# A change to a kernel

A Trainium2 kernel in raw Bass. Each change is traced through the code before it is run; then its result is given, and at the end why.

## The inputs

From the reference program:

~~~python
kernel_name = 'mk_adaln_d1_jaxref_r8_7c14a1'
~~~

The reference program's inputs, by name, type and shape:

~~~text
L0_attn_x: float32 [8, 512, 128]
L0_attn_A: float32 [64, 64]
L0_attn_Bw: float32 [64, 128]
L0_attn_Bb: float32 [64]
L0_attn_Cw: float32 [128, 64]
L0_attn_Cb: float32 [128]
L0_attn_Dw: float32 [128, 128]
L0_attn_Db: float32 [128]
L0_attn_W_ih: float32 [384, 128]
L0_attn_b_ih: float32 [384]
L0_attn_W_hh: float32 [384, 128]
L0_attn_b_hh: float32 [384]
L0_attn_proj_w: float32 [128, 128]
L0_attn_proj_b: float32 [128]
L0_attn_gate_w: float32 [2, 128]
L0_attn_gate_b: float32 [2]
L0_ffn_gate_w: float32 [8, 128]
L0_ffn_w1: float32 [8, 128, 512]
L0_ffn_b1: float32 [8, 512]
L0_ffn_w2: float32 [8, 512, 128]
L0_ffn_b2: float32 [8, 128]
L0_c: float32 [8, 128]
L0_wmod: float32 [128, 768]
~~~

## The kernel

This version passes the check below.

~~~python
import concourse.bass as bass
from concourse import mybir
from contextlib import ExitStack
F32 = mybir.dt.float32
BF16 = mybir.dt.bfloat16
ALU = mybir.AluOpType
ACT = mybir.ActivationFunctionType
AX = mybir.AxisListType
P = 128
B = 8
T = 16
NT = 32
SSM = 64
E = 8
FC = 4
EPS = 1e-5
ZS_COLS = 2 * B
BANK = 512
WIDE = 96
KB = 3
W_HH, W_IH, W_B, W_DG = 0, 3 * P, 6 * P, 7 * P
W_PROJ = W_DG + P + 2
W_ROUTE = W_PROJ + P
W_MOD = W_ROUTE + E
W_ALL = W_MOD + 6 * P
BI_OUT = 0
BI_B2 = BI_OUT + 2 * P + 2
BI_ALL = BI_B2 + E * P
CB_N, CB_IH, CB_HH = 0, 2, 5
CB_ALL = 8
C_ID, C_SCORE = 0, P
C_ALL = C_SCORE + E
Y_S, Y_G, Y_R = 0, P, P + 2
FFN0 = 10
SEED_STEPS = 6
BIAS_STEPS = 9
LOOP_FIRST, LOOP_TURNS = 4, 13
def adaln_kernel(nc, x, silu_in, weights, ssm_weights, w1, b1, w2, col_bias, bias_a, bias_b,
                 bias_const, const, out):
    ctx = ExitStack()
    with ctx:
        def sb(name, shape, dt=F32):
            return ctx.enter_context(nc.sbuf_tensor(name, shape, dt))
        def bank(name):
            return ctx.enter_context(nc.psum_tensor(name, [P, 512], F32))
        def sem(name):
            return ctx.enter_context(nc.semaphore(name))
        x_sb = sb("x_sb", [P, NT * P])
        w_sb = sb("w_sb", [P, W_ALL])
        ws_sb = sb("ws_sb", [SSM, SSM + P])
        w1_sb = sb("w1_sb", [P, E * FC * P])
        w2_sb = sb("w2_sb", [P, E * FC * P])
        b1_sb = sb("b1_sb", [P, E * FC])
        cb_sb = sb("cb_sb", [P, CB_ALL])
        gate_bias = sb("gate_bias", [P, 3])
        r_seed = sb("r_seed", [P, P])
        n_seed = sb("n_seed", [P, 2 * P])
        zs_seed = sb("zs_seed", [P, T * ZS_COLS])
        const_sb = sb("const_sb", [P, C_ALL])
        ba_sb = sb("ba_sb", [KB, BI_ALL])
        bb_sb = sb("bb_sb", [KB, BI_ALL])
        bc_sb = sb("bc_sb", [KB, KB])
        part_f = sb("part_f", [KB, BI_ALL])
        part_b = sb("part_b", [KB, BI_ALL], BF16)
        bias_bf = sb("bias_bf", [KB, BI_ALL], BF16)
        ones_bf = sb("ones_bf", [KB, P], BF16)
        ct_sb = sb("ct_sb", [P, B])
        ct_sig = sb("ct_sig", [P, B])
        ct_tok = sb("ct_tok", [P, P])
        mod = sb("mod", [P, 6 * P])
        mod_a = sb("mod_a", [P, 2 * P])
        mod_s = sb("mod_s", [P, 2 * P])
        h_hist = sb("h_hist", [P, 2, P])
        h_scan = sb("h_scan", [P, 2, 3 * WIDE])
        zeros = sb("zeros", [P, P])
        s_hist = sb("s_hist", [SSM, 2, P])
        r_fac = sb("r_fac", [P, 2, B, 2])
        z_fac = sb("z_fac", [P, 2, 2, B, 3])
        nhn = sb("nhn", [P, 2, B, 3])
        eps = sb("eps", [P, 1])
        half = sb("half", [P, 1])
        st1 = sb("st1", [P, 6])
        ve1 = sb("ve1", [P, 1])
        ve2 = sb("ve2", [P, 1])
        mv1 = sb("mv1", [P, 2])
        rs1 = sb("rs1", [P, 1])
        xn1 = sb("xn1", [P, P])
        xc1 = sb("xc1", [P, P])
        h1 = sb("h1", [P, P])
        h1T = sb("h1T", [P, 2, P])
        g_sb = sb("g_sb", [P, 2])
        yr_sb = sb("yr_sb", [P, P])
        mix = sb("mix", [P, P])
        mixg = sb("mixg", [P, P])
        x1_sb = sb("x1_sb", [P, 2, P])
        st2 = sb("st2", [P, 6])
        mv2 = sb("mv2", [P, 2])
        rs2 = sb("rs2", [P, 1])
        xn2 = sb("xn2", [P, P])
        xc2 = sb("xc2", [P, P])
        h2 = sb("h2", [P, P])
        h2T = sb("h2T", [P, 2, P])
        lmax = sb("lmax", [P, 1])
        ld = sb("ld", [P, E])
        sp = sb("sp", [P, E])
        sn = sb("sn", [P, E])
        rn = sb("rn", [P, E])
        ex = sb("ex", [P, E])
        esum = sb("esum", [P, 1])
        prob = sb("prob", [P, 1])
        score = sb("score", [P, E])
        top = sb("top", [P, 1])
        sel = sb("sel", [P, 2, E])
        hid_a = sb("hid_a", [P, 2, P])
        hid_b = sb("hid_b", [P, 2, P])
        acc = sb("acc", [P, 2, P])
        accg = sb("accg", [P, P])
        o_sb = sb("o_sb", [P, 2, P])
        nr_bank = [bank("nr_bank0"), bank("nr_bank1")]
        zs_bank = bank("zs_bank")
        hid_bank = [bank("hid_bank_a"), bank("hid_bank_b")]
        y_bank = [bank("y_bank0"), bank("y_bank1")]
        work = bank("work")
        c_loaded, s_loaded, m_loaded = sem("c_loaded"), sem("s_loaded"), sem("m_loaded")
        x0_loaded, w_loaded, x_loaded = sem("x0_loaded"), sem("w_loaded"), sem("x_loaded")
        w1_loaded, w2_loaded = sem("w1_loaded"), sem("w2_loaded")
        bias_step, ones_set = sem("bias_step"), sem("ones_set")
        ct_sig_done, ct_done, ct_ready = sem("ct_sig_done"), sem("ct_done"), sem("ct_ready")
        mod_filled, mod_copied, mod_step, mod_ready = (
            sem("mod_filled"), sem("mod_copied"), sem("mod_step"), sem("mod_ready"))
        state_zeroed, half_set, hist_ready = sem("state_zeroed"), sem("half_set"), sem("hist_ready")
        r_ready, z_ready, hn_ready = sem("r_ready"), sem("z_ready"), sem("hn_ready")
        sigr_ready, sig_ready = sem("sigr_ready"), sem("sig_ready")
        r_seeded, n_seeded, zs_seeded, seed_step = sem("r_seeded"), sem("n_seeded"), sem("zs_seeded"), sem("seed_step")
        pre_n_ready, hs_ready, tanh_ready, h_ready = (
            sem("pre_n_ready"), sem("hs_ready"), sem("tanh_ready"), sem("h_ready"))
        ve1_done, ve2_done, rs1_ready, rs2_ready = sem("ve1_done"), sem("ve2_done"), sem("rs1_ready"), sem("rs2_ready")
        ln1_step, ln1_ready, h1_step, h1_ready = sem("ln1_step"), sem("ln1_ready"), sem("h1_step"), sem("h1_ready")
        h1T_filled, h1T_ready = sem("h1T_filled"), sem("h1T_ready")
        y_filled, gates_ready, yr_ready, mix_ready = (
            sem("y_filled"), sem("gates_ready"), sem("yr_ready"), sem("mix_ready"))
        mixg_done, x1_ready, ln2_step, ln2_ready = sem("mixg_done"), sem("x1_ready"), sem("ln2_step"), sem("ln2_ready")
        h2_step, h2_ready, h2T_filled, h2T_ready = sem("h2_step"), sem("h2_ready"), sem("h2T_filled"), sem("h2T_ready")
        logits_filled, lmax_done, ld_ready, sp_ready = (
            sem("logits_filled"), sem("lmax_done"), sem("ld_ready"), sem("sp_ready"))
        route_step, prob_done, sel_ready = sem("route_step"), sem("prob_done"), sem("sel_ready")
        w1a_ready, w1b_ready, relu_a_ready, relu_b_ready = (
            sem("w1a_ready"), sem("w1b_ready"), sem("relu_a_ready"), sem("relu_b_ready"))
        w2_done, acc_done, accg_done, o_ready, stored = (
            sem("w2_done"), sem("acc_done"), sem("accg_done"), sem("o_ready"),
            [sem("stored0"), sem("stored1")])
        def ge(eng, s, n):
            if not isinstance(n, int) or n > 0:
                eng.wait_ge(s, n)
        def exists(tile):
            return not isinstance(tile, int) or 0 <= tile < NT
        def slots(eng, slot):
            for c in range(LOOP_FIRST):
                slot(c, c % 2, c // 2)
            with eng.Fori(0, LOOP_TURNS) as i:
                for q in range(2):
                    slot(i * 2 + (LOOP_FIRST + q), q, i + LOOP_FIRST // 2)
            for c in range(LOOP_FIRST + 2 * LOOP_TURNS, NT + 2):
                slot(c, c % 2, c // 2)
        def ffn_steps(c, q, t, lag):
            n = t - FFN0 - lag
            back = 0
            while n < 0:
                n += T
                back += 1
            return c - 1 - back, (q + 1 + back) % 2, n
        def tail(c, t):
            return isinstance(c, int) and c >= NT and (c, t) != (NT, 0)
        def hidden(block_b, c, t, s):
            banks = nr_bank if tail(c, t) and s % 2 else hid_bank
            return banks[block_b][:, 0:P]
        def prev(q, t):
            return (q, (t - 1) * B) if t else (1 - q, (T - 1) * B)
        def r_cols(q, t, width=B):
            return nr_bank[1 - q][:, 2 * P + t * B:2 * P + t * B + width]
        def n_pairs(q, t, width=B):
            return nr_bank[q][:, 2 * t * B:2 * (t * B + width)].rearrange("p (b k) -> p b k", k=2)
        def h_now(k, width=B):
            return h_scan[:, k, 0:3 * width].rearrange("p (b m) -> p b m", m=3)[:, :, 2]
        def z_cols(q, t, width=B):
            at = (q * T + t) * ZS_COLS
            return slice(at, min(at + width, BANK))
        def s_cols(q, t):
            at = (q * T + t) * ZS_COLS + B
            return slice(at, at + B)
        def zs_half(q):
            return zs_bank[:, q * T * ZS_COLS:(q + 1) * T * ZS_COLS]
        mod_sa, mod_ca, mod_ga, mod_sb, mod_cb, mod_gb = (mod[:, k * P:(k + 1) * P] for k in range(6))
        ident = const_sb[:, C_ID:C_ID + P]
        ones_tok = ones_bf[:, :]
        block = ctx.enter_context(nc.Block())
        @block.sync
        def _(eng):
            eng.dma_start(ct_sb[:, :], silu_in[:, :]).then_inc(c_loaded, 16)
            eng.dma_start(x_sb[:, 0:P], x[:, 0:P]).then_inc(x0_loaded, 16)
            eng.dma_start(const_sb[:, :], const[:, :]).then_inc(s_loaded, 16)
            eng.dma_start(ws_sb[:, :], ssm_weights[:, :]).then_inc(s_loaded, 16)
            eng.dma_start(cb_sb[:, :], col_bias[:, :]).then_inc(s_loaded, 16)
            eng.dma_start(b1_sb[:, :], b1[:, :]).then_inc(s_loaded, 16)
            eng.dma_start(x_sb[:, P:], x[:, P:]).then_inc(x_loaded, 16)
            eng.dma_start(w1_sb[:, :], w1[:, :]).then_inc(w1_loaded, 16)
            eng.dma_start(w2_sb[:, :], w2[:, :]).then_inc(w2_loaded, 16)
            def slot(c, q, pair):
                j = c - 2
                if exists(j):
                    ge(eng, o_ready, j + 1)
                    if isinstance(j, int):
                        dst = out[:, j * P:(j + 1) * P]
                    else:
                        dst = out[:, bass.ds(j * P, P)]
                    eng.dma_start(dst, o_sb[:, q, :]).then_inc(stored[q], 16)
            slots(eng, slot)
            for q in range(2):
                eng.wait_ge(stored[q], 16 * NT // 2)
        @block.gpsimd
        def _(eng):
            eng.memset(h_scan[:, :, :], 0.0).then_inc(state_zeroed, 1)
            eng.memset(nhn[:, :, :, :], 0.0).then_inc(state_zeroed, 1)
            eng.memset(r_fac[:, :, :, 0], 0.0).then_inc(state_zeroed, 1)
            eng.memset(z_fac[:, :, 0, :, 0], 0.0).then_inc(state_zeroed, 1)
            eng.memset(z_fac[:, :, 0, :, 1], -1.0).then_inc(state_zeroed, 1)
            eng.memset(s_hist[:, 1, (T - 1) * B:], 0.0).then_inc(state_zeroed, 1)
            eng.memset(zeros[:, :], 0.0).then_inc(half_set, 1)
            eng.memset(half[:, :], -0.5).then_inc(half_set, 1)
            eng.memset(eps[:, :], EPS).then_inc(half_set, 1)
            eng.wait_ge(half_set, 3)
            def rstd(j, mv, ve, rs, step, ve_done, rs_ready):
                ge(eng, step, 2 * j + 2)
                nc.gpsimd.tensor_tensor(ve[:, :], mv[:, 1:2], eps[:, :], ALU.add).then_inc(ve_done, 1)
                ge(eng, ve_done, j + 1)
                nc.gpsimd.tensor_tensor(rs[:, :], ve[:, :], half[:, :], ALU.pow).then_inc(rs_ready, 1)
            def pre_rstd(j):
                rstd(j, mv1, ve1, rs1, ln1_step, ve1_done, rs1_ready)
            def pre_modulate(j):
                ge(eng, ln1_ready, j + 1)
                ge(eng, h1T_filled, j)
                nc.gpsimd.tensor_tensor(xc1[:, :], xn1[:, :], mod_ca, ALU.mult).then_inc(h1_step, 1)
                ge(eng, h1_step, j + 1)
                nc.gpsimd.tensor_tensor(h1[:, :], xc1[:, :], mod_sa, ALU.add).then_inc(h1_ready, 1)
            def slot(c, q, pair):
                if exists(c + 1):
                    pre_rstd(c + 1)
                j = c - 1
                if exists(j):
                    ge(eng, mix_ready, j + 1)
                    nc.gpsimd.tensor_tensor(mixg[:, :], mix[:, :], mod_ga, ALU.mult).then_inc(mixg_done, 1)
                    ge(eng, mixg_done, j + 1)
                    xs = x_sb[:, j * P:(j + 1) * P] if isinstance(j, int) else x_sb[:, bass.ds(j * P, P)]
                    nc.gpsimd.tensor_tensor(x1_sb[:, 1 - q, :], mixg[:, :], xs, ALU.add).then_inc(x1_ready, 1)
                if exists(c + 1):
                    pre_modulate(c + 1)
                if exists(j):
                    rstd(j, mv2, ve2, rs2, ln2_step, ve2_done, rs2_ready)
                    ge(eng, ln2_ready, j + 1)
                    nc.gpsimd.tensor_tensor(xc2[:, :], xn2[:, :], mod_cb, ALU.mult).then_inc(h2_step, 1)
                    ge(eng, h2_step, j + 1)
                    nc.gpsimd.tensor_tensor(h2[:, :], xc2[:, :], mod_sb, ALU.add).then_inc(h2_ready, 1)
                j = c - 2
                if exists(j):
                    ge(eng, acc_done, E * (j + 1))
                    ge(eng, o_ready, j)
                    nc.gpsimd.tensor_tensor(accg[:, :], acc[:, q, :], mod_gb, ALU.mult).then_inc(accg_done, 1)
                    ge(eng, accg_done, j + 1)
                    ge(eng, stored[q], pair * 16 - 16)
                    nc.gpsimd.tensor_tensor(o_sb[:, q, :], accg[:, :], x1_sb[:, q, :], ALU.add).then_inc(o_ready, 1)
            pre_rstd(0)
            eng.wait_ge(mod_ready, 1)
            pre_modulate(0)
            slots(eng, slot)
        @block.scalar
        def _(eng):
            eng.dma_start(w_sb[:, W_MOD:], weights[:, W_MOD:]).then_inc(m_loaded, 16)
            eng.dma_start(ba_sb[:, :], bias_a[:, :]).then_inc(w_loaded, 16)
            eng.dma_start(bb_sb[:, :], bias_b[:, :]).then_inc(w_loaded, 16)
            eng.dma_start(bc_sb[:, :], bias_const[:, :]).then_inc(w_loaded, 16)
            eng.dma_start(w_sb[:, 0:W_MOD], weights[:, 0:W_MOD]).then_inc(w_loaded, 16)
            eng.wait_ge(c_loaded, 16)
            nc.scalar.activation(ct_sig[:, :], ct_sb[:, :], ACT.Sigmoid).then_inc(ct_sig_done, 1)
            for k in range(2):
                eng.wait_ge(mod_filled, k + 1)
                nc.scalar.copy(mod[:, k * 3 * P:(k + 1) * 3 * P],
                               nr_bank[k][:, 0:3 * P]).then_inc(mod_copied, 1)
            def pre_transposed(j, q):
                ge(eng, h1T_filled, j + 1)
                nc.scalar.copy(h1T[:, q, :], work[:, 0:P]).then_inc(h1T_ready, 1)
            def seed_r(q):
                nc.scalar.copy(r_cols(q, 0, P), r_seed[:, :]).then_inc(r_seeded, 1)
            def slot(c, q, pair):
                for t in range(T):
                    g = c * T + t
                    if exists(c):
                        ge(eng, r_ready, g + 1)
                        nc.scalar.activation(r_fac[:, t % 2, :, 1], r_cols(q, t),
                                             ACT.Sigmoid).then_inc(sigr_ready, 1)
                        ge(eng, z_ready, g + 1)
                        nc.scalar.activation(z_fac[:, t % 2, :, :, 2],
                                             zs_bank[:, z_cols(q, t, ZS_COLS)].rearrange("p (g b) -> p g b", b=B),
                                             ACT.Sigmoid).then_inc(sig_ready, 1)
                        ge(eng, pre_n_ready, g + 1)
                        nc.scalar.activation(nhn[:, t % 2, :, 0:3:2],
                                             n_pairs(q, t)[:, :, 1:2].to_broadcast([P, B, 2]),
                                             ACT.Tanh).then_inc(tanh_ready, 1)
                        if t == 3 and exists(c + 1):
                            seed_r(1 - q)
                    j, jq, s = ffn_steps(c, q, t, 0)
                    if exists(j):
                        ge(eng, w1a_ready, j * T + s + 1)
                        u = s // 2 * FC + s % 2 * 2
                        nc.scalar.activation(hid_a[:, s % 2, :], hidden(0, c, t, s), ACT.Relu,
                                             bias=b1_sb[:, u:u + 1]).then_inc(relu_a_ready, 1)
                    if exists(c + 1):
                        if t == 7:
                            pre_transposed(c + 1, 1 - q)
                    j = c - 1
                    if exists(j):
                        if t == 2:
                            ge(eng, y_filled, j + 1)
                            nc.scalar.activation(g_sb[:, :], work[:, Y_G:Y_G + 2], ACT.Sigmoid).then_inc(gates_ready, 1)
                            ge(eng, gates_ready, j + 1)
                            nc.scalar.activation(yr_sb[:, :], work[:, Y_R:Y_R + P], ACT.Copy,
                                                 scale=g_sb[:, 1:2]).then_inc(yr_ready, 1)
                        if t == 9:
                            ge(eng, h2T_filled, j + 1)
                            nc.scalar.copy(h2T[:, 1 - q, :], work[:, 0:P]).then_inc(h2T_ready, 1)
                        if t == 12:
                            ge(eng, ld_ready, j + 1)
                            ge(eng, sel_ready, j)
                            nc.scalar.activation(sp[:, :], ld[:, :], ACT.Sigmoid).then_inc(sp_ready, 1)
                            nc.scalar.activation(sn[:, :], ld[:, :], ACT.Sigmoid, scale=-1.0).then_inc(sp_ready, 1)
            eng.wait_ge(seed_step, SEED_STEPS)
            eng.wait_ge(mod_copied, 2)
            seed_r(0)
            pre_transposed(0, 0)
            slots(eng, slot)
        @block.vector
        def _(eng):
            eng.wait_ge(ct_sig_done, 1)
            nc.vector.tensor_tensor(ct_sig[:, :], ct_sig[:, :], ct_sb[:, :], ALU.mult).then_inc(ct_done, 1)
            eng.wait_ge(ct_done, 1)
            nc.vector.tensor_copy(ct_tok[:, :].rearrange("p (t b) -> p t b", b=B),
                                  ct_sig[:, :].unsqueeze(1).to_broadcast([P, T, B])).then_inc(ct_ready, 1)
            def layer_norm(j, xs, st, mv, rs, xn, step, rs_ready, ready, part):
                if part == 0:
                    nc.vector.bn_stats(st[:, :], xs).then_inc(step, 1)
                if part == 1:
                    if isinstance(j, int):
                        ge(eng, step, 2 * j + 1)
                    nc.vector.bn_aggr(mv[:, :], st[:, :]).then_inc(step, 1)
                if part == 2:
                    ge(eng, rs_ready, j + 1)
                    nc.vector.tensor_scalar(xn[:, :], xs, mv[:, 0:1], rs[:, 0:1],
                                            ALU.subtract, ALU.mult).then_inc(ready, 1)
            def pre(j, part):
                xs = x_sb[:, j * P:(j + 1) * P] if isinstance(j, int) else x_sb[:, bass.ds(j * P, P)]
                if part == 2:
                    ge(eng, h1_step, j)
                layer_norm(j, xs, st1, mv1, rs1, xn1, ln1_step, rs1_ready, ln1_ready, part)
            eng.wait_ge(x0_loaded, 16)
            for part in range(3):
                pre(0, part)
            eng.wait_ge(mod_copied, 2)
            pair = mod[:, :].rearrange("p (s k n) -> p s k n", k=3, n=P)
            ma = mod_a[:, :].rearrange("p (s n) -> p s n", n=P)
            ms = mod_s[:, :].rearrange("p (s n) -> p s n", n=P)
            nc.vector.tensor_scalar(pair[:, :, 1, :], pair[:, :, 1, :], 1.0, None, ALU.add).then_inc(mod_step, 1)
            nc.vector.tensor_scalar(ms, pair[:, :, 2, :], 0.0, 2.0, ALU.is_ge, ALU.mult).then_inc(mod_step, 1)
            nc.vector.scalar_tensor_tensor(out=ma, in0=pair[:, :, 2, :], scalar=-1.0, in1=pair[:, :, 2, :],
                                           op0=ALU.mult, op1=ALU.max).then_inc(mod_step, 1)
            eng.wait_ge(mod_step, 3)
            nc.vector.tensor_scalar(ma, ma, 0.25, None, ALU.max).then_inc(mod_step, 1)
            eng.wait_ge(mod_step, 4)
            nc.vector.scalar_tensor_tensor(out=pair[:, :, 2, :], in0=ms, scalar=-1.0, in1=ma,
                                           op0=ALU.add, op1=ALU.mult).then_inc(mod_ready, 1)
            eng.wait_ge(s_loaded, 64)
            eng.wait_ge(half_set, 3)
            nc.vector.tensor_tensor(gate_bias[:, :], cb_sb[:, CB_IH:CB_IH + 3], cb_sb[:, CB_HH:CB_HH + 3],
                                    ALU.add).then_inc(seed_step, 1)
            eng.wait_ge(seed_step, 1)
            nc.vector.tensor_scalar(r_seed[:, :], zeros[:, :], gate_bias[:, 0:1], None, ALU.add).then_inc(seed_step, 1)
            seed_v = zs_seed[:, :].rearrange("p (t g b) -> p t g b", g=2, b=B)
            zero_v = zeros[:, :].rearrange("p (t b) -> p t b", b=B)
            seed_n = n_seed[:, :].rearrange("p (c k) -> p c k", k=2)
            for g in range(2):
                nc.vector.tensor_scalar(seed_v[:, :, g, :], zero_v, gate_bias[:, 1 + g:2 + g], None,
                                        ALU.add).then_inc(seed_step, 1)
                nc.vector.tensor_scalar(seed_n[:, :, g], zeros[:, :], cb_sb[:, CB_N + g:CB_N + g + 1], None,
                                        ALU.add).then_inc(seed_step, 1)
            eng.wait_ge(seed_step, SEED_STEPS)
            eng.wait_ge(mod_copied, 2)
            def seed_zs(q, part):
                half = slice(part * P, (part + 1) * P)
                nc.vector.tensor_copy(zs_half(q)[:, half], zs_seed[:, half]).then_inc(zs_seeded, 1)
            def seed_n_part(q, part):
                half = slice(part * P, (part + 1) * P)
                nc.vector.tensor_copy(nr_bank[q][:, half], n_seed[:, half]).then_inc(n_seeded, 1)
            seed_n_part(0, 0)
            seed_n_part(0, 1)
            eng.wait_ge(mod_filled, 3)
            seed_zs(0, 0)
            seed_zs(0, 1)
            nc.vector.memset(ones_bf[:, :], 1.0).then_inc(ones_set, 1)
            eng.wait_ge(w_loaded, 64)
            n = 0
            def step(ins):
                nonlocal n
                n += 1
                ins.then_inc(bias_step, 1)
                eng.wait_ge(bias_step, n)
            step(nc.vector.tensor_tensor(part_f[:, :], ba_sb[:, :], bb_sb[:, :], ALU.add))
            for k in range(3):
                mask = bc_sb[:, k:k + 1]
                step(nc.vector.tensor_copy(part_b[:, :], part_f[:, :]))
                if k == 0:
                    step(nc.vector.tensor_scalar(bias_bf[:, :], part_b[:, :], mask, None, ALU.mult))
                else:
                    step(nc.vector.scalar_tensor_tensor(out=bias_bf[:, :], in0=part_b[:, :], scalar=mask,
                                                        in1=bias_bf[:, :], op0=ALU.mult, op1=ALU.add))
                if k < 2:
                    step(nc.vector.tensor_tensor(part_f[:, :], part_f[:, :], part_b[:, :], ALU.subtract))
            eng.wait_ge(x_loaded, 16)
            eng.wait_ge(state_zeroed, 6)
            def route(j, jq, t):
                if t == 10:
                    ge(eng, logits_filled, j + 1)
                    nc.vector.reduce_max(lmax[:, :], work[:, 0:E], AX.X).then_inc(lmax_done, 1)
                if t == 11:
                    ge(eng, lmax_done, j + 1)
                    nc.vector.tensor_scalar(ld[:, :], work[:, 0:E], lmax[:, 0:1], None,
                                            ALU.subtract).then_inc(ld_ready, 1)
                    ge(eng, ld_ready, j + 1)
                    nc.vector.scalar_tensor_tensor(out=score[:, :], in0=ld[:, :], scalar=0.0,
                                                   in1=const_sb[:, C_SCORE:C_SCORE + E],
                                                   op0=ALU.is_ge, op1=ALU.mult).then_inc(route_step, 1)
                if t == 12:
                    ge(eng, route_step, 5 * j + 1)
                    nc.vector.reduce_max(top[:, :], score[:, :], AX.X).then_inc(route_step, 1)
                    ge(eng, sp_ready, 2 * j + 2)
                    nc.vector.reciprocal(rn[:, :], sn[:, :]).then_inc(route_step, 1)
                if t == 13:
                    ge(eng, route_step, 5 * j + 3)
                    nc.vector.tensor_tensor(ex[:, :], sp[:, :], rn[:, :], ALU.mult).then_inc(route_step, 1)
                    ge(eng, route_step, 5 * j + 4)
                    nc.vector.reduce_sum(esum[:, :], ex[:, :], AX.X).then_inc(route_step, 1)
                    ge(eng, route_step, 5 * j + 5)
                    nc.vector.reciprocal(prob[:, :], esum[:, :]).then_inc(prob_done, 1)
                if t == 14:
                    ge(eng, prob_done, j + 1)
                    nc.vector.tensor_scalar(sel[:, jq, :], score[:, :], top[:, 0:1], prob[:, 0:1],
                                            ALU.is_equal, ALU.mult).then_inc(sel_ready, 1)
            def slot(c, q, pair):
                for t in range(T):
                    g = c * T + t
                    pq, pc = prev(q, t)
                    k = t % 2
                    cols = slice(t * B, (t + 1) * B)
                    if exists(c) and (c, t) != (0, 0) if isinstance(c, int) else True:
                        ge(eng, h_ready, g)
                        nc.vector.tensor_copy(nhn[:, k, :, 1], h_now(1 - k))
                    if exists(c):
                        ge(eng, sigr_ready, g + 1)
                        ge(eng, hn_ready, g + 1)
                        pairs = nr_bank[q][:, 2 * t * B:2 * (t + 1) * B]
                        nc.vector.tensor_tensor_scan(pairs, r_fac[:, k, :, :].rearrange("p b k -> p (b k)"), pairs,
                                                     0.0, ALU.mult, ALU.add).then_inc(pre_n_ready, 1)
                    if not isinstance(c, int) or 0 < g <= NT * T:
                        if isinstance(c, int):
                            ge(eng, h_ready, g)
                        nc.vector.tensor_copy(h_hist[:, pq, pc:pc + B], h_now(1 - k)).then_inc(hist_ready, 1)
                    if exists(c):
                        if t in (1, 2) and exists(c + 1):
                            seed_n_part(1 - q, t - 1)
                        ge(eng, sig_ready, g + 1)
                        nc.vector.tensor_tensor(s_hist[:, q, cols], zs_bank[0:SSM, s_cols(q, t)],
                                                z_fac[0:SSM, k, 1, :, 2], ALU.mult).then_inc(hs_ready, 1)
                        if t in (4, 5) and exists(c + 1):
                            seed_zs(1 - q, t - 4)
                        ge(eng, tanh_ready, g + 1)
                        nc.vector.tensor_tensor_scan(h_scan[:, k, 0:3 * B],
                                                     z_fac[:, k, 0, :, :].rearrange("p b m -> p (b m)"),
                                                     nhn[:, k, :, :].rearrange("p b m -> p (b m)"),
                                                     0.0, ALU.mult, ALU.add).then_inc(h_ready, 1)
                    if exists(c - 1) and t == 14:
                        route(c - 1, 1 - q, t)
                    j, jq, s = ffn_steps(c, q, t, 0)
                    if exists(j):
                        ge(eng, w1b_ready, j * T + s + 1)
                        u = s // 2 * FC + s % 2 * 2 + 1
                        nc.vector.tensor_scalar(hid_b[:, s % 2, :], hidden(1, c, t, s), b1_sb[:, u:u + 1], 0.0,
                                                ALU.add, ALU.max).then_inc(relu_b_ready, 1)
                    j, jq, s = ffn_steps(c, q, t, 4)
                    if exists(j) and s % 2 == 0:
                        e = s // 2
                        ge(eng, w2_done, j * T + 2 * e + 2)
                        if e == 0:
                            ge(eng, sel_ready, j + 1)
                            nc.vector.tensor_scalar(acc[:, jq, :], y_bank[0][:, 0:P], sel[:, jq, 0:1], None,
                                                    ALU.mult).then_inc(acc_done, 1)
                        else:
                            ge(eng, acc_done, E * j + e)
                            nc.vector.scalar_tensor_tensor(out=acc[:, jq, :], in0=y_bank[e % 2][:, 0:P],
                                                           scalar=sel[:, jq, e:e + 1], in1=acc[:, jq, :],
                                                           op0=ALU.mult, op1=ALU.add).then_inc(acc_done, 1)
                    if exists(c - 1) and 10 <= t <= 13:
                        route(c - 1, 1 - q, t)
                    if exists(c + 1) and t in (1, 2, 4):
                        pre(c + 1, min(t - 1, 2))
                    j = c - 1
                    if exists(j):
                        if t == 3:
                            ge(eng, yr_ready, j + 1)
                            ge(eng, mixg_done, j)
                            nc.vector.scalar_tensor_tensor(out=mix[:, :], in0=work[:, Y_S:Y_S + P],
                                                           scalar=g_sb[:, 0:1], in1=yr_sb[:, :],
                                                           op0=ALU.mult, op1=ALU.add).then_inc(mix_ready, 1)
                        if t in (5, 6, 7):
                            if t == 5:
                                ge(eng, x1_ready, j + 1)
                            if t == 7:
                                ge(eng, h2_step, j)
                            layer_norm(j, x1_sb[:, 1 - q, :], st2, mv2, rs2, xn2, ln2_step, rs2_ready, ln2_ready, t - 5)
            slots(eng, slot)
        @block.tensor
        def _(eng):
            mm = nc.tensor.matmul
            eng.wait_ge(ct_ready, 1)
            eng.wait_ge(m_loaded, 16)
            for k in range(2):
                wm = w_sb[:, W_MOD + k * 3 * P:W_MOD + (k + 1) * 3 * P]
                mm(nr_bank[k][:, 0:3 * P], ct_tok[:, :], wm, start=True, stop=True)
                mm(nr_bank[k][:, 3 * P:BANK], ct_tok[:, :], wm[:, 0:BANK - 3 * P],
                   start=False, stop=True, skip_group_check=True).then_inc(mod_filled, 1)
            mm(zs_bank[:, :], ct_tok[:, :], w_sb[:, W_MOD:W_MOD + BANK], start=True, stop=True).then_inc(mod_filled, 1)
            def pre(j, q, part):
                if part == 0:
                    ge(eng, h1_ready, j + 1)
                    nc.tensor.transpose(work[:, 0:P], h1[:, :], ident).then_inc(h1T_filled, 1)
                if part == 1:
                    ge(eng, n_seeded, 2 * j + 2)
                    ge(eng, h1T_ready, j + 1)
                    mm(n_pairs(q, 0, P)[:, :, 1], w_sb[:, W_IH + 2 * P:W_IH + 3 * P], h1T[:, q, :],
                       start=False, stop=True, skip_group_check=True)
                if part == 2:
                    ge(eng, r_seeded, j + 1)
                    mm(r_cols(q, 0, P), w_sb[:, W_IH:W_IH + P], h1T[:, q, :],
                       start=False, stop=True, skip_group_check=True)
                if part in (3, 4):
                    g = part - 3
                    w = (W_IH + P, W_B)[g]
                    ge(eng, zs_seeded, 2 * j + 2)
                    mm(zs_half(q).rearrange("p (t g b) -> p t g b", g=2, b=B)[:, :, g, :], w_sb[:, w:w + P],
                       h1T[:, q, :], start=False, stop=True, skip_group_check=True)
            eng.wait_ge(s_loaded, 64)
            pre(0, 0, 0)
            eng.wait_ge(w_loaded, 64)
            for part in range(1, 5):
                pre(0, 0, part)
            eng.wait_ge(state_zeroed, 6)
            def state_space(q, t, pq, pc):
                mm(zs_bank[0:SSM, s_cols(q, t)], ws_sb[:, 0:SSM], s_hist[:, pq, pc:pc + B],
                   start=False, stop=True, skip_group_check=True)
            state_space(0, 0, 1, (T - 1) * B)
            eng.wait_ge(bias_step, BIAS_STEPS)
            eng.wait_ge(ones_set, 1)
            loaded = []
            def second_layer(c, q, t):
                j, jq, s = ffn_steps(c, q, t, 1)
                if exists(j):
                    if not loaded:
                        eng.wait_ge(w2_loaded, 16)
                        loaded.append(1)
                    e = s // 2
                    y = y_bank[e % 2][:, 0:P]
                    if s % 2 == 0:
                        ge(eng, acc_done, E * j + e - 1)
                        mm(y, ones_tok, bias_bf[:, BI_B2 + e * P:BI_B2 + (e + 1) * P], start=True, stop=False)
                    u = (e * FC + s % 2 * 2) * P
                    ge(eng, relu_a_ready, j * T + s + 1)
                    mm(y, hid_a[:, s % 2, :], w2_sb[:, u:u + P], start=False, stop=False)
                    ge(eng, relu_b_ready, j * T + s + 1)
                    mm(y, hid_b[:, s % 2, :], w2_sb[:, u + P:u + 2 * P], start=False,
                       stop=s % 2 == 1).then_inc(w2_done, 1)
            def slot(c, q, pair):
                for t in range(T):
                    g = c * T + t
                    pq, pc = prev(q, t)
                    if exists(c):
                        ge(eng, h_ready, g)
                        h = h_now((t + 1) % 2, WIDE)
                        mm(r_cols(q, t, WIDE), w_sb[:, W_HH:W_HH + P], h,
                           start=False, stop=True, skip_group_check=True).then_inc(r_ready, 1)
                        if t == 4 and exists(c + 1):
                            ge(eng, r_seeded, c + 2)
                        mm(n_pairs(q, t, WIDE)[:, :, 0], w_sb[:, W_HH + 2 * P:W_HH + 3 * P], h,
                           start=False, stop=True, skip_group_check=True).then_inc(hn_ready, 1)
                        z_at = z_cols(q, t, WIDE)
                        mm(zs_bank[:, z_at], w_sb[:, W_HH + P:W_HH + 2 * P], h[:, 0:z_at.stop - z_at.start],
                           start=False, stop=True, skip_group_check=True).then_inc(z_ready, 1)
                    if not tail(c, t):
                        second_layer(c, q, t)
                    j = c - 1
                    if exists(j):
                        jq = 1 - q
                        if t == 0:
                            ge(eng, ld_ready, j)
                            mm(work[:, 0:2 * P + 2], ones_tok, bias_bf[:, BI_OUT:BI_OUT + 2 * P + 2],
                               start=True, stop=False)
                            mm(work[:, 0:P + 2], h1T[:, jq, :], w_sb[:, W_DG:W_DG + P + 2], start=False, stop=False)
                        if t == 1:
                            ge(eng, hist_ready, c * T)
                            mm(work[:, Y_R:Y_R + P], h_hist[:, jq, 0:P], w_sb[:, W_PROJ:W_PROJ + P],
                               start=False, stop=False)
                        if t == 2:
                            mm(work[:, Y_S:Y_S + P], s_hist[:, jq, :], ws_sb[:, SSM:SSM + P],
                               start=False, stop=True).then_inc(y_filled, 1)
                        if t == 9:
                            ge(eng, h2_ready, j + 1)
                            if exists(c + 1):
                                ge(eng, h1T_ready, c + 2)
                            nc.tensor.transpose(work[:, 0:P], h2[:, :], ident).then_inc(h2T_filled, 1)
                        if t == 10:
                            ge(eng, h2T_ready, j + 1)
                            mm(work[:, 0:E], h2T[:, jq, :], w_sb[:, W_ROUTE:W_ROUTE + E],
                               start=True, stop=True).then_inc(logits_filled, 1)
                    if exists(c + 1):
                        if t == 7:
                            ge(eng, mix_ready, c)
                            pre(c + 1, 1 - q, 0)
                    j, jq, s = ffn_steps(c, q, t, 0)
                    u = (s // 2 * FC + s % 2 * 2) * P
                    if exists(j):
                        if not loaded:
                            eng.wait_ge(w1_loaded, 16)
                        if s == 0:
                            ge(eng, h2T_ready, j + 1)
                        mm(hidden(0, c, t, s), w1_sb[:, u:u + P], h2T[:, jq, :],
                           start=True, stop=True).then_inc(w1a_ready, 1)
                    nt = t + 1
                    recur = exists(c) and (nt < T or exists(c + 1))
                    if recur:
                        ge(eng, hs_ready, g + 1)
                        ge(eng, tanh_ready, g + 1)
                        if t in (4, 5) and exists(c + 1):
                            ge(eng, zs_seeded, 2 * c - 1 + t)
                    if exists(j):
                        mm(hidden(1, c, t, s), w1_sb[:, u + P:u + 2 * P], h2T[:, jq, :],
                           start=True, stop=True).then_inc(w1b_ready, 1)
                    if recur:
                        state_space(q if nt < T else 1 - q, nt % T, q, t * B)
                    if exists(c + 1) and t in (8, 11, 12, 13):
                        pre(c + 1, 1 - q, max(t - 9, 1))
                    if tail(c, t):
                        second_layer(c, q, t)
            slots(eng, slot)
def kernel(**inputs):
    import numpy as np
    import concourse.bacc as bacc
    from concourse.bass_utils import run_bass_kernel_spmd
    a = {k.removeprefix("L0_"): np.asarray(v) for k, v in inputs.items()}
    f32 = np.float32
    def zeros(*shape):
        return np.zeros(shape, f32)
    x = a["attn_x"].reshape(B, NT, T, P).transpose(2, 0, 1, 3).reshape(P, NT * P)
    bw = zeros(P, P)
    bw[:, 0:SSM] = a["attn_Bw"].T
    weights = np.concatenate([a["attn_W_hh"].T, a["attn_W_ih"].T, bw, a["attn_Dw"].T, a["attn_gate_w"].T,
                              a["attn_proj_w"].T, a["ffn_gate_w"].T, a["wmod"]], axis=1)
    ssm_weights = np.concatenate([a["attn_A"].T, a["attn_Cw"].T], axis=1)
    w1 = a["ffn_w1"].transpose(1, 0, 2).reshape(P, E * FC * P)
    w2 = a["ffn_w2"].reshape(E, FC, P, P).transpose(2, 0, 1, 3).reshape(P, E * FC * P)
    b1 = a["ffn_b1"].reshape(E * FC, P).T
    bb = zeros(P)
    bb[0:SSM] = a["attn_Bb"]
    b_ih, b_hh = a["attn_b_ih"].reshape(3, P), a["attn_b_hh"].reshape(3, P)
    col_bias = np.stack([b_hh[2], b_ih[2], b_ih[0], b_ih[1], bb, b_hh[0], b_hh[1], zeros(P)], axis=1)
    def rows(out_row, b2):
        return np.tile(np.concatenate([out_row, b2]), (KB, 1))
    bias_a = rows(np.concatenate([a["attn_Cb"], a["attn_gate_b"], a["attn_proj_b"]]), a["ffn_b2"].reshape(-1))
    bias_b = rows(np.concatenate([a["attn_Db"], zeros(2), zeros(P)]), zeros(E * P))
    part_mask = np.eye(KB, dtype=f32)
    const = zeros(P, C_ALL)
    const[:, C_ID:C_ID + P] = np.eye(P, dtype=f32)
    const[:, C_SCORE:C_SCORE + E] = np.arange(E, 0, -1, dtype=f32)
    arrays = dict(x=x, silu_in=a["c"].T, weights=weights, ssm_weights=ssm_weights, w1=w1, b1=b1, w2=w2,
                  col_bias=col_bias, bias_a=bias_a, bias_b=bias_b, bias_const=part_mask, const=const)
    nc = bacc.Bacc("TRN2", target_bir_lowering=False, num_devices=1)
    feeds, args = {}, []
    for name, array in arrays.items():
        array = np.ascontiguousarray(array)
        feeds[f"in_{name}"] = array
        args.append(nc.dram_tensor(f"in_{name}", array.shape, mybir.dt.from_np(array.dtype),
                                   kind="ExternalInput").ap())
    args.append(nc.dram_tensor("out_0", (P, NT * P), F32, kind="ExternalOutput").ap())
    adaln_kernel(nc, *args)
    r = run_bass_kernel_spmd(nc, [feeds], core_ids=[0])
    o = np.asarray(r.results[0]["out_0"]).reshape(T, B, NT, P)
    return np.ascontiguousarray(o.transpose(1, 2, 0, 3).reshape(B, NT * T, P))
~~~

## The check

Each version is built for the chip and then run in the instruction-level simulator with its race detector on. The run must end, and the outputs must be finite and agree with the reference within bounds. A version can fail by a data race, a semaphore race, a deadlock, NaN or inf, wrong values, a read of memory that it has not written, or a refusal by the build. The simulator fills memory that was never written with NaN and refuses most reads of bytes that still belong to an earlier tile.

## Change 1, to the kernel above

~~~diff
--- before.py
+++ after.py
@@ -458,40 +458,15 @@
                     pq, pc = prev(q, t)
                     k = t % 2
                     cols = slice(t * B, (t + 1) * B)
-                    if exists(c) and (c, t) != (0, 0) if isinstance(c, int) else True:
-                        ge(eng, h_ready, g)
-                        nc.vector.tensor_copy(nhn[:, k, :, 1], h_now(1 - k))
                     if exists(c):
                         ge(eng, sigr_ready, g + 1)
                         ge(eng, hn_ready, g + 1)
                         pairs = nr_bank[q][:, 2 * t * B:2 * (t + 1) * B]
                         nc.vector.tensor_tensor_scan(pairs, r_fac[:, k, :, :].rearrange("p b k -> p (b k)"), pairs,
                                                      0.0, ALU.mult, ALU.add).then_inc(pre_n_ready, 1)
-                    if not isinstance(c, int) or 0 < g <= NT * T:
-                        if isinstance(c, int):
-                            ge(eng, h_ready, g)
-                        nc.vector.tensor_copy(h_hist[:, pq, pc:pc + B], h_now(1 - k)).then_inc(hist_ready, 1)
                     if exists(c):
                         if t in (1, 2) and exists(c + 1):
                             seed_n_part(1 - q, t - 1)
-                        ge(eng, sig_ready, g + 1)
-                        nc.vector.tensor_tensor(s_hist[:, q, cols], zs_bank[0:SSM, s_cols(q, t)],
-                                                z_fac[0:SSM, k, 1, :, 2], ALU.mult).then_inc(hs_ready, 1)
-                        if t in (4, 5) and exists(c + 1):
-                            seed_zs(1 - q, t - 4)
-                        ge(eng, tanh_ready, g + 1)
-                        nc.vector.tensor_tensor_scan(h_scan[:, k, 0:3 * B],
-                                                     z_fac[:, k, 0, :, :].rearrange("p b m -> p (b m)"),
-                                                     nhn[:, k, :, :].rearrange("p b m -> p (b m)"),
-                                                     0.0, ALU.mult, ALU.add).then_inc(h_ready, 1)
-                    if exists(c - 1) and t == 14:
-                        route(c - 1, 1 - q, t)
-                    j, jq, s = ffn_steps(c, q, t, 0)
-                    if exists(j):
-                        ge(eng, w1b_ready, j * T + s + 1)
-                        u = s // 2 * FC + s % 2 * 2 + 1
-                        nc.vector.tensor_scalar(hid_b[:, s % 2, :], hidden(1, c, t, s), b1_sb[:, u:u + 1], 0.0,
-                                                ALU.add, ALU.max).then_inc(relu_b_ready, 1)
                     j, jq, s = ffn_steps(c, q, t, 4)
                     if exists(j) and s % 2 == 0:
                         e = s // 2
@@ -505,6 +480,28 @@
                             nc.vector.scalar_tensor_tensor(out=acc[:, jq, :], in0=y_bank[e % 2][:, 0:P],
                                                            scalar=sel[:, jq, e:e + 1], in1=acc[:, jq, :],
                                                            op0=ALU.mult, op1=ALU.add).then_inc(acc_done, 1)
+                    if exists(c):
+                        ge(eng, sig_ready, g + 1)
+                        nc.vector.tensor_tensor(s_hist[:, q, cols], zs_bank[0:SSM, s_cols(q, t)],
+                                                z_fac[0:SSM, k, 1, :, 2], ALU.mult).then_inc(hs_ready, 1)
+                        if t in (4, 5) and exists(c + 1):
+                            seed_zs(1 - q, t - 4)
+                        ge(eng, tanh_ready, g + 1)
+                        nc.vector.tensor_tensor_scan(h_scan[:, k, 0:3 * B],
+                                                     z_fac[:, k, 0, :, :].rearrange("p b m -> p (b m)"),
+                                                     nhn[:, k, :, :].rearrange("p b m -> p (b m)"),
+                                                     0.0, ALU.mult, ALU.add).then_inc(h_ready, 1)
+                        ge(eng, h_ready, g + 1)
+                        nc.vector.tensor_copy(nhn[:, 1 - k, :, 1], h_now(k))
+                        nc.vector.tensor_copy(h_hist[:, q, cols], h_now(k)).then_inc(hist_ready, 1)
+                    if exists(c - 1) and t == 14:
+                        route(c - 1, 1 - q, t)
+                    j, jq, s = ffn_steps(c, q, t, 0)
+                    if exists(j):
+                        ge(eng, w1b_ready, j * T + s + 1)
+                        u = s // 2 * FC + s % 2 * 2 + 1
+                        nc.vector.tensor_scalar(hid_b[:, s % 2, :], hidden(1, c, t, s), b1_sb[:, u:u + 1], 0.0,
+                                                ALU.add, ALU.max).then_inc(relu_b_ready, 1)
                     if exists(c - 1) and 10 <= t <= 13:
                         route(c - 1, 1 - q, t)
                     if exists(c + 1) and t in (1, 2, 4):
~~~

### Trace

1. Hunks in order.
- Removed from the top of the Vector step: the wait `ge(eng, h_ready, g)` and the copy into `nhn[:, k, :, 1]` (buffers nhn, h_scan).
- Removed after the pre-n scan: the wait and the copy into `h_hist[:, pq, pc:pc + B]` with its hist_ready increment.
- Removed from their old place, and added again further down: the s_hist product (zs_bank, z_fac, sig_ready, hs_ready), seed_zs, the h scan (tanh_ready, h_ready), `route` for t == 14 (sel, sel_ready) and the hid_b relu (w1b_ready, relu_b_ready).
- The acc block (y_bank, sel, acc, w2_done, sel_ready, acc_done) therefore now stands straight after seed_n_part and before all of those.
- Added after the h scan: `ge(eng, h_ready, g + 1)`, a copy to `nhn[:, 1 - k, :, 1]`, and a copy to `h_hist[:, q, cols]` that increments hist_ready.

2. The nhn copy. Is column 1 right at each scan? For c=0, t=0, k=0, column 1 is the 0.0 of the gpsimd memset, behind `eng.wait_ge(state_zeroed, 6)`. After that scan, h_ready reaches 1, the wait for 1 passes, and h_now(0) goes to nhn[:, 1, :, 1]. Step t=1 scans nhn[:, 1]. T is even, so k alternates across slots too. Values are unchanged.

3. Is this copy finished before the next scan reads it? It has no increment of its own. The next pre-n scan follows it on Vector and increments pre_n_ready. ScalarE waits for that before Tanh, and the h scan waits for tanh_ready g+1. ScalarE and VectorE queues are strict FIFO by the Trainium skill's PSUM page, and two further Vector instructions lie between copy and scan. The skill's Vector page reports that one intervening op removes the stale read, and here a semaphore round trip is present as well. Tanh writes columns 0 and 2 only, after pre_n_ready, so it does not meet the copy.

4. The h_hist copy. The old index prev(q, t+1) is (q, t*B) inside a slot and (q, 15*B) at its end, equal to `cols`. Increments were g=1..512 and are now one per step, 512 in total. PE at slot c, t=1 waits for hist_ready c*T: for c=1 that is 16, exactly the steps of slot 0. The old reader of h_hist[:, q] ran at slot c-1, t=1, ahead on PE of the matmuls that lead to this step's h. The count and the order hold.

5. New operands: both copies are SBUF to SBUF on Vector with shapes [P, 8], the same views as before. No space is added.

6. The acc block, lag 4. ffn_steps gives n = t - 14. In slot 0 every j is negative, so nothing runs. In slot 1, t=0..13 gives n negative, back=1, j=-1: nothing. At c=1, t=14: n=0, j=0, jq=0, s=0, e=0. This is the first trip.

7. Its first wait is `ge(eng, w2_done, j * T + 2 * e + 2)`, that is 2. Step s=1 of second_layer (lag 1) is issued by PE at t=12, and its hid_b relu by Vector at t=11. Both precede t=14 and depend on nothing later, so w2_done reaches 2. This wait closes even in the new place.

8. Its second wait is `ge(eng, sel_ready, j + 1)`, here sel_ready >= 1. Who increments sel_ready? Only `route` in its `if t == 14:` branch, through `nc.vector.tensor_scalar(sel[:, jq, :], ...).then_inc(sel_ready, 1)`. It is called by `if exists(c - 1) and t == 14: route(c - 1, 1 - q, t)`.

9. Where does that call stand now? After the acc block, after the s_hist product and after the h scan, on the same Vector stream. The other route call covers only `10 <= t <= 13`. So at c=1, t=14 sel_ready is 0: route for j=0 has not run, and no earlier slot has a valid j. In the old order route stood before acc and supplied the 1.

10. Does another engine release it? ScalarE only waits on sel_ready, with `ge(eng, sel_ready, j)`; gpsimd and PE never touch it. Vector halts. PE then stalls on hs_ready and tanh_ready or h_ready, ScalarE on later increments, and gpsimd on acc_done.

11. Could something fail earlier? At t=1,2 seed_n_part keeps its place before the h scan, so PE's next r matmul is still held by h_ready. At t=4,5 seed_zs keeps its place between the s_hist product and the scan, and PE still waits for zs_seeded. Steps 2 to 4 cover the copies. acc has not touched y_bank before the stall, so the moved read cannot collide. Nothing earlier turns up.

12. Weighing: the copies are sound, but the acc block was lifted above the producer of its own sel_ready wait. That is certain on every schedule, in the second slot. The forecast is a deadlock at c=1, t=14, Vector waiting for sel_ready 1.

Verdict before the run: it deadlocks (chance of passing: 2 in 100).

### Result

The version deadlocked.

~~~text
DeadlockException: Deadlock detected!
simulate(): machine quiescent with 28 timeline(s) still parked — deadlock:
  core 0 I-154: parked on SemWait { wait: SyncWait { sync_type: semaphore, id: 137, ant_name: Some("ln1_step"), wait_mode: sem_ge_imm, wait_value: Some(8), wait_reg: None }, receive_overhead_ns: 35 }
  core 0 I-2088: parked on SemWait { wait: SyncWait { sync_type: semaphore, id: 161, ant_name: Some("sel_ready"), wait_mode: sem_ge_imm, wait_value: Some(1), wait_reg: None }, receive_overhead_ns: 7 }
[cut]
~~~

## Trying a fix

Steps 8 and 9 found it: `sel_ready` with wait_value 1 (I-2088) is the acc wait. The `ln1_step` line, value 8, is Pool's `2 * j + 2` for j=3, a consequence. The rest is cut. The t == 14 `route` call must precede the acc block.

~~~diff
--- before.py
+++ after.py
@@ -468,4 +468,6 @@
                         if t in (1, 2) and exists(c + 1):
                             seed_n_part(1 - q, t - 1)
+                    if exists(c - 1) and t == 14:
+                        route(c - 1, 1 - q, t)
                     j, jq, s = ffn_steps(c, q, t, 4)
                     if exists(j) and s % 2 == 0:
@@ -495,6 +497,4 @@
                         nc.vector.tensor_copy(nhn[:, 1 - k, :, 1], h_now(k))
                         nc.vector.tensor_copy(h_hist[:, q, cols], h_now(k)).then_inc(hist_ready, 1)
-                    if exists(c - 1) and t == 14:
-                        route(c - 1, 1 - q, t)
                     j, jq, s = ffn_steps(c, q, t, 0)
                     if exists(j):
~~~

At t=14 `route` needs only `prob_done`, which Vector supplied at t=13, so `sel_ready` reaches j+1 before acc waits. The early acc's `w2_done` count comes from PE at t-2, whose relus Vector has already issued, and PE's next y_bank reuse waits for `acc_done`. `hist_ready` still totals 512. The remaining risk is a race on the moved copies that the deadlock hid; the h_ready wait and the tanh round trip make that unlikely. Chance of passing: 90 in 100.

The patched version passed the check.

The run confirms the order fault and its cure: with `route` ahead of acc, the version passes. It was not run on a chip. One phrase in the forecast is false, "whose relus Vector has already issued": ScalarE issues the `hid_a` relu, VectorE only `hid_b`. The patch gives up running the t=14 `route` behind the h scan. No other acc wait lacks its producer. The copies passed only together with the moved blocks.

## Why change 1 failed

The deciding rule is that a wait cannot be met by an increment behind it on the same in-order stream. The order comes from the code, and the VectorE queue is strict FIFO, as step 3 says. Before the change, the t == 14 `route` call stood ahead of the acc block and protected it. A chip would hang too (not run): the skill's page on debugging hangs lists unsatisfiable semaphore waits as a cause.

The trace in hindsight. The forecast was right, and by the real cause. Steps 8 and 9 decided it.

Step 10 is false in "gpsimd on acc_done". Gpsimd meets `pre_rstd(3)` first in slot 2 and parks there on `ln1_step`. Its list for PE is also too wide: PE passes `h_ready` for t=14 and parks on `hs_ready`, while that step's Tanh still runs, because the pre-n scan stands ahead of the stalled wait.

Step 3's "two further Vector instructions lie between copy and scan" holds only as a minimum besides the pre-n scan: these are the `h_hist` copy and the `s_hist` product. Many steps add relu, acc, seed or route instructions. Its conclusion stands.

In the failing run Vector stops in slot 1, so that run does not settle the moved copies for later slots. The patched version keeps them and passes the simulator. The trace named no second fault.

To carry over. When a block with a semaphore wait is moved up within one engine's stream, find every increment of that semaphore and check, for every trip from the block's first real one on, that none of the needed ones now lies behind the wait on the same stream, or on another engine behind something that stream has yet to supply.
